# Normalised deformable convolutions, a gated recurrent layer and a top-two expert mixture

A Trainium2 kernel in raw Bass, and a series of changes to it. Each change is traced through the code, then its result is given.

The kernel puts images 0–3 on partitions 0–63 and images 4–7 on partitions 64–127, and runs four normalisations, each followed by a residual block. The two deformable convolutions build bilinear sampling matrices on VectorE, transpose them on PE into a ring of banks 3–5, copy them out on ScalarE and accumulate the sampled taps in `bank[6]`. The recurrent layer walks 16 rows of 16 steps: PE adds the `lv` product to gate sums prepared one row ahead in banks 0–3, ScalarE and VectorE update the cell and `hr`, and each finished row is copied into `hup` and added to `xs`. The mixture evaluates all eight experts with the `w13` weights split into bf16 parts and accumulates each output scaled by its gate. Every engine has its own instruction stream, and counting semaphores, some with a starting credit, order the sharing between them.

## The inputs

The reference program's inputs, by name, type and shape:

~~~text
x: float32 [8, 64, 16, 16]
L0_conv_w_off: float32 [27, 64, 3, 3]
L0_conv_b_off: float32 [27]
L0_conv_w: float32 [64, 64, 3, 3]
L0_conv_b: float32 [64]
L0_conv_gamma: float32 [64]
L0_conv_beta: float32 [64]
L0_conv_run_mean: float32 [64]
L0_conv_run_var: float32 [64]
L0_ffn_U_i: float32 [64, 64]
L0_ffn_V_i: float32 [64, 64]
L0_ffn_b_i: float32 [64]
L0_ffn_U_f: float32 [64, 64]
L0_ffn_V_f: float32 [64, 64]
L0_ffn_b_f: float32 [64]
L0_ffn_U_c: float32 [64, 64]
L0_ffn_V_c: float32 [64, 64]
L0_ffn_b_c: float32 [64]
L0_ffn_U_o: float32 [64, 64]
L0_ffn_V_o: float32 [64, 64]
L0_ffn_b_o: float32 [64]
L1_conv_offset_w: float32 [27, 64, 3, 3]
L1_conv_offset_b: float32 [27]
L1_conv_dcn_w: float32 [64, 64, 3, 3]
L1_ffn_router_w: float32 [8, 64]
L1_ffn_w1: float32 [8, 682, 64]
L1_ffn_w2: float32 [8, 64, 682]
L1_ffn_w3: float32 [8, 682, 64]
~~~

## The kernel

This version passes the check below.

~~~python
from contextlib import ExitStack
import concourse.bass as bass
from concourse import mybir
F32 = mybir.dt.float32
BF16 = mybir.dt.bfloat16
ALU = mybir.AluOpType
ACT = mybir.ActivationFunctionType
AX = mybir.AxisListType
B, C, H, W = 8, 64, 16, 16
T = H * W
BQ = B // 2
COLS = BQ * T
P = 2 * C
TAPS = 9
OFF = 3 * TAPS
PW = W + 2
PADN = PW * PW
NP = 6
KG = 3
MATS = 2 * TAPS * 2
TG = 4
NG = MATS // TG
LAG = 2
RING = 3
SLOTS = 2 * W
E = 8
HID = 682
HT = -(-HID // 128)
HP = HT * 128
NCH = 4
CH = B * T // NCH
JJ = CH // 128
def build(nc, x, consts, conv_w, conv_b, sample_w, bn, lstm_u, lstm_v, lstm_b, router, w13, w2, out):
    with ExitStack() as ctx:
        def sb(name, shape, dt=F32):
            return ctx.enter_context(nc.sbuf_tensor(name, shape, dt))
        def sem(name):
            return ctx.enter_context(nc.semaphore(name))
        bank = [ctx.enter_context(nc.psum_tensor(f"bank{i}", [P, 512], F32)) for i in range(8)]
        tent_c = sb("tent_c", [P, 2, 2, TAPS, 16])
        ident = sb("ident", [P, P])
        mean_w = sb("mean_w", [P, P])
        rank_c = sb("rank_c", [P, E])
        xs = sb("xs", [P, COLS])
        xn = sb("xn", [P, COLS + T])
        xc = sb("xc", [P, COLS])
        sq = sb("sq", [P, COLS])
        pad = [sb(f"pad{p}", [P, PADN]) for p in range(2)]
        convw = [sb(f"convw{l}", [P, 2, NP, OFF]) for l in range(2)]
        convb = sb("convb", [OFF, 2])
        samw = [sb(f"samw{l}", [P, 2, TAPS * C]) for l in range(2)]
        bnp = sb("bnp", [P, 6])
        bnw = sb("bnw", [P, 6])
        om = sb("om", [OFF, T])
        omt = [sb(f"omt{p}", [P, 2, OFF]) for p in range(2)]
        sig = [sb(f"sig{p}", [P, 2, TAPS]) for p in range(2)]
        dist = sb("dist", [P, 2, 2 * TAPS, 16])
        ndist = sb("ndist", [P, 2, 2 * TAPS, 16])
        tent = [sb(f"tent{p}", [P, 2, 2 * TAPS, 16]) for p in range(2)]
        tentx = [sb(f"tentx{p}", [P, 2, TAPS, 16]) for p in range(2)]
        st = [sb(f"st{p}", [P, 2, TAPS, 256]) for p in range(2)]
        smat = sb("smat", [P, RING, TG, 128])
        zw = [sb(f"zw{p}", [P, 2, TAPS * C]) for p in range(2)]
        osb = sb("osb", [P, 2, 2, C])
        ores = sb("ores", [P, T])
        lu = sb("lu", [P, 2, 192])
        lv = sb("lv", [C, 192])
        lb = sb("lb", [1, 192])
        ones = sb("ones", [1, 128])
        hr = sb("hr", [C, SLOTS, B])
        gate_i = sb("gate_i", [C, B, 2])
        cell = sb("cell", [C, B, 2])
        tcell = sb("tcell", [C, B])
        cand = sb("cand", [C, B, 2])
        og = sb("og", [C, B])
        hup = sb("hup", [P, 2, BQ, W])
        rw = sb("rw", [P, 2 * E])
        stage = sb("stage", [P, 2, 2 * HP])
        resid = sb("resid", [P, 2 * HP])
        wa = sb("wa", [P, E, 2 * HP], BF16)
        wb = sb("wb", [P, E, 2 * HP], BF16)
        wc = sb("wc", [P, E, 2 * HP], BF16)
        w2s = sb("w2s", [P, E, HT, C])
        def over(t, at, shape, dt=F32):
            n = 1
            for s in shape[1:]:
                n *= s
            flat = t.rearrange("p a b c -> p (a b c)")
            if dt == BF16:
                return flat[:, at:at + n // 2].bitcast(BF16)
            return flat[:, at:at + n]
        epsc = sb("epsc", [P, 2])
        st0, st1 = st[0][:, :, :, :], st[1][:, :, :, :]
        r12 = over(st0, 0, [P, 2 * COLS], BF16)
        r13 = over(st0, 1024, [P, 2 * COLS], BF16)
        x1 = over(st0, 2048, [P, COLS], BF16)
        x2 = over(st0, 2560, [P, COLS], BF16)
        x3 = over(st0, 3072, [P, COLS], BF16)
        acc = over(st1, 0, [P, 1024]).rearrange("p (j h c) -> p j h c", j=8, h=2)
        silu = over(st1, 1024, [P, 1024]).rearrange("p (u n) -> p u n", u=2)
        hid = over(st1, 2048, [P, 1536]).rearrange("p (u n) -> p u n", u=3)
        gt = over(st1, 3584, [P, 1024]).rearrange("p (k g e) -> p k g e", k=8, e=E)
        spare = smat[:, :, :, :].rearrange("p a b c -> p (a b c)")
        small = spare[:, 0:128].rearrange("p (k g) -> p k g", k=8)
        g1 = spare[:, 128:256].rearrange("p (j h e) -> p j h e", j=8, h=2)
        ge = spare[:, 256:272].rearrange("p (j h) -> p j h", j=8)
        S = {}
        def s(name):
            if name not in S:
                S[name] = sem(name)
            return S[name]
        for l in range(2):
            for n in ("pad_main", "pad_shift", "conv_done", "om_sb", "omt_ps", "omt_sb", "z_ps", "z_act",
                      "z_dve", "sig", "tent", "st_ready", "tr_done", "tr_copied", "sz_done",
                      "dist", "ndist", "tents", "osb", "out_ps", "out_sb", "res"):
                s(f"c{l}_{n}")
        for l in range(4):
            for n in ("mean", "xc", "sq", "var", "sd", "rs", "xn"):
                s(f"n{l}_{n}")
        for n in ("ld_const", "ld_x", "ld_conv", "ld_lstm", "ld_w2", "zero", "bn_a", "bn_d", "g_a", "g_b", "split_up", "tick", "tick_d", "g_c", "m_ge", "m_sm", "stage_in0", "stage_in1",
                  "split", "split_done", "l_x", "l_gi", "l_o", "l_act", "l_oact", "l_c", "l_tc", "l_h", "l_hc",
                  "l_up", "l_res", "l_init", "m_parts", "m_rep", "m_log", "m_max", "m_exp", "m_g", "m_acc0",
                  "m_h", "m_silu", "m_hid", "m_y", "m_acc", "m_tr", "m_out", "st_out"):
            s(n)
        def pixels(t, p0, p1, b4):
            return t[p0:p1, bass.ts(b4, T)]
        block = ctx.enter_context(nc.Block())
        @block.sync
        def _(sp):
            sp.dma_start(xs[0:C, :].rearrange("c (b t) -> c b t", b=BQ), x[0]).then_inc(s("ld_x"), 16)
            sp.dma_start(xs[C:P, :].rearrange("c (b t) -> c b t", b=BQ), x[1]).then_inc(s("ld_x"), 16)
            sp.dma_start(mean_w[:, :], consts[:, 0:P]).then_inc(s("ld_const"), 16)
            sp.dma_start(ident[:, :], consts[:, P:2 * P]).then_inc(s("ld_const"), 16)
            sp.dma_start(rank_c[:, :], consts[:, 2 * P:2 * P + E]).then_inc(s("ld_const"), 16)
            sp.dma_start(tent_c[:, :, :, :, :].rearrange("p a b c d -> p (a b c d)"),
                         consts[:, 2 * P + E:]).then_inc(s("ld_const"), 16)
            def load_expert(e, q):
                for hf in range(2):
                    sp.dma_start(stage[hf * C:hf * C + C, q, :], w13[e]).then_inc(s(f"stage_in{q}"), 16)
            load_expert(0, 0)
            load_expert(1, 1)
            with sp.Fori(1, E // 2) as i:
                for q in range(2):
                    sp.wait_ge(s("split"), 2 * i + q - 1)
                    load_expert(2 * i + q, q)
            for q in range(2):
                sp.wait_ge(s("m_out"), q + 1)
                for hf in range(2):
                    sp.dma_start(out[hf][:, 2 * q:2 * q + 2, :],
                                 xs[hf * C:hf * C + C, q * 512:q * 512 + 512]
                                 .rearrange("c (b t) -> c b t", b=2)).then_inc(s("st_out"), 16)
            sp.wait_ge(s("st_out"), 64)
        @block.tensor
        def _(pe):
            def norm(l, ready):
                for wait_sem, v in ready:
                    pe.wait_ge(s(wait_sem), v)
                for j in range(2):
                    nc.tensor.matmul(bank[j][:, :], mean_w[:, :], xs[:, j * 512:j * 512 + 512],
                                     start=True, stop=True).then_inc(s(f"n{l}_mean"), 1)
                for j in range(2):
                    pe.wait_ge(s(f"n{l}_sq"), j + 1)
                    nc.tensor.matmul(bank[2 + j][:, :], mean_w[:, :], sq[:, j * 512:j * 512 + 512],
                                     start=True, stop=True).then_inc(s(f"n{l}_var"), 1)
            def conv(l):
                c = f"c{l}_"
                pe.sem_inc(s(c + "tr_done"), 1 + NG)
                pe.sem_inc(s(c + "sz_done"), 1)
                pe.sem_inc(s(c + "out_ps"), 1)
                def offsets(m, p):
                    pe.wait_ge(s(c + "pad_main"), 2 * m + 2)
                    pe.wait_ge(s(c + "pad_shift"), m + 1)
                    pe.wait_ge(s(c + "omt_sb"), m)
                    img = pad[p][:, :].rearrange("p (y x) -> p y x", x=PW)
                    for j in range(NP):
                        ky, kx = j // 2, 2 * (j % 2)
                        mm = nc.tensor.matmul(bank[0][0:OFF, 0:T], convw[l][:, p, j, :],
                                              img[:, ky:ky + H, kx:kx + W], start=(j == 0), stop=(j == NP - 1))
                    mm.then_inc(s(c + "conv_done"), 1)
                    def taps(half):
                        pe.wait_ge(s(c + "z_act"), 2 * m + half)
                        pe.wait_ge(s(c + "z_dve"), 2 * m + half)
                        src = sq[:, p * T + half * 128:p * T + half * 128 + 128]
                        for j in range(2):
                            mm = nc.tensor.matmul(bank[1 + j][:, 0:288], src,
                                                  samw[l][:, p, j * 288:j * 288 + 288], start=True, stop=True)
                            mm.then_inc(s(c + "z_ps"), 1)
                    taps(0)
                    pe.wait_ge(s("ld_const"), 64)
                    pe.wait_ge(s(c + "om_sb"), m + 1)
                    for t in range(2):
                        mm = nc.tensor.transpose(bank[0][:, 256 + t * OFF:256 + (t + 1) * OFF],
                                                 om[:, t * 128:t * 128 + 128], ident[0:OFF, 0:OFF])
                    mm.then_inc(s(c + "omt_ps"), 1)
                    taps(1)
                def sample(m, p):
                    for g in range(NG + LAG):
                        if g < NG:
                            last = TG * g + TG - 1
                            pe.wait_ge(s(c + "st_ready"), 1 + 6 * m + last // (2 * KG) + 1)
                            if g >= RING:
                                pe.wait_ge(s(c + "tr_copied"), 1 + NG * m + g - RING + 1)
                            else:
                                pe.wait_ge(s(c + "tr_copied"), 1 + NG * m)
                            for k in range(TG):
                                t, tap, half = (TG * g + k) // 18, (TG * g + k) % 18 // 2, k % 2
                                mm = nc.tensor.transpose(bank[3 + g % RING][:, k * 128:k * 128 + 128],
                                                         st[p][:, t, tap, half * 128:half * 128 + 128], ident[:, :])
                            mm.then_inc(s(c + "tr_done"), 1)
                        if g >= LAG:
                            h = g - LAG
                            pe.wait_ge(s(c + "tr_copied"), 1 + NG * m + h + 1)
                            if h == 0:
                                pe.wait_ge(s(c + "z_act"), 2 * m + 2)
                                pe.wait_ge(s(c + "z_dve"), 2 * m + 2)
                            for k in range(TG):
                                a = TG * h + k
                                t, tap, half = a // 18, a % 18 // 2, k % 2
                                mm = nc.tensor.matmul(bank[6][:, (2 * p + t) * C:(2 * p + t + 1) * C],
                                                      smat[:, h % RING, k, :],
                                                      zw[p][:, half, tap * C:tap * C + C],
                                                      start=(p == 0 and a == 0), stop=(a % 18 == 17),
                                                      skip_group_check=True)
                            mm.then_inc(s(c + "sz_done"), 1)
                def turn(i):
                    pe.wait_ge(s(c + "osb"), i + 1)
                    pe.wait_ge(s(c + "out_sb"), 1 + i)
                    for t in range(2):
                        mm = nc.tensor.transpose(bank[7][:, t * 128:t * 128 + 128],
                                                 osb[:, t, :, :].rearrange("p h c -> p (h c)"), ident[:, :])
                    mm.then_inc(s(c + "out_ps"), 1)
                def pair(i, last):
                    offsets(2 * i + 1, 1)
                    sample(2 * i, 0)
                    if not last:
                        offsets(2 * i + 2, 0)
                    sample(2 * i + 1, 1)
                    turn(i)
                offsets(0, 0)
                with pe.Fori(0, BQ - 1) as i:
                    pair(i, False)
                pair(BQ - 1, True)
            pe.wait_ge(s("ld_const"), 64)
            norm(0, [("ld_x", 32)])
            pe.wait_ge(s("ld_conv"), 16 * 5)
            pe.wait_ge(s("n0_xn"), 2)
            conv(0)
            norm(1, [("c0_res", 1 + BQ)])
            pe.wait_ge(s("ld_lstm"), 16 * 3)
            pe.wait_ge(s("n1_xn"), 2)
            pe.wait_ge(s("l_init"), 4)
            def gates_x(r, q):
                for (bk, lo, m) in ((bank[q], 0, 128), (bank[2 + q], 128, C)):
                    nc.tensor.matmul(bk[0:m, 0:128], lb[:, lo:lo + m], ones[:, :],
                                     start=True, stop=False, skip_group_check=True)
                    for hf in range(2):
                        rhs = xn[:, bass.ds(r * W, COLS)].rearrange("p (b t) -> p b t", b=BQ)[:, :, 0:W]
                        nc.tensor.matmul(bk[0:m, hf * C:hf * C + C], lu[:, hf, lo:lo + m], rhs,
                                         start=False, stop=False, skip_group_check=True)
            gates_x(0, 0)
            with pe.Fori(0, H // 2) as i:
                for q in range(2):
                    for t in range(W):
                        slot = q * W + t
                        pe.wait_ge(s("l_h"), SLOTS * i + slot + 1)
                        prev = hr[:, (slot - 1) % SLOTS, :]
                        gi = bank[q][:, 0:128].rearrange("p (b t) -> p t b", t=W)[:, t, :]
                        go = bank[2 + q][0:C, 0:128].rearrange("p (b t) -> p t b", t=W)[:, t, :]
                        nc.tensor.matmul(gi, lv[:, 0:128], prev, start=False, stop=True,
                                         skip_group_check=True).then_inc(s("l_gi"), 1)
                        nc.tensor.matmul(go, lv[:, 128:192], prev, start=False, stop=True,
                                         skip_group_check=True).then_inc(s("l_o"), 1)
                        if t == 4:
                            gates_x(2 * i + q + 1, 1 - q)
            pe.wait_ge(s("ld_w2"), 48)
            norm(2, [("l_res", H + 2)])
            pe.wait_ge(s("n2_xn"), 2)
            conv(1)
            norm(3, [("c1_res", 1 + BQ)])
            pe.wait_ge(s("n3_xn"), 2)
            for j in range(8):
                mm = nc.tensor.matmul(bank[6][:, j * 16:j * 16 + 16], xn[:, j * 128:j * 128 + 128], rw[:, :],
                                      start=(j == 0), stop=True, skip_group_check=True)
            mm.then_inc(s("m_log"), 1)
            pe.wait_ge(s("m_rep"), 8)
            pe.wait_ge(s("split_done"), 1 + E)
            pe.wait_ge(s("split_up"), E)
            pe.wait_ge(s("ld_w2"), 48)
            U = NCH * HT
            with pe.Fori(0, E) as e:
                for u in range(U + 1):
                    if u < U:
                        ch, t = u // HT, u % HT
                        tok = slice(ch * CH, ch * CH + CH)
                        if u >= 2:
                            pe.wait_ge(s("m_hid"), 1 + U * e + u - 1)
                        else:
                            pe.wait_ge(s("m_hid"), 1 + U * e)
                        for k in range(2):
                            col = k * HP + t * 128
                            bk = bank[2 * k + u % 2]
                            nc.tensor.matmul(bk[:, :], wa[:, e, col:col + 128], r12[:, tok], start=True, stop=False)
                            nc.tensor.matmul(bk[:, :], wb[:, e, col:col + 128], r12[:, tok], start=False, stop=False)
                            mm = nc.tensor.matmul(bk[:, :], wc[:, e, col:col + 128], r13[:, tok],
                                                  start=False, stop=True)
                            mm.then_inc(s("m_h"), 1)
                    if u >= 1:
                        v = u - 1
                        ch, t = v // HT, v % HT
                        pe.wait_ge(s("m_hid"), 1 + U * e + v + 1)
                        if t == 0:
                            if ch >= 2:
                                pe.wait_ge(s("m_acc"), 1 + NCH * e + ch - 1)
                            else:
                                pe.wait_ge(s("m_acc"), 1 + NCH * e)
                        for j in range(JJ):
                            mm = nc.tensor.matmul(bank[4 + ch % 2][:, j * C:j * C + C],
                                                  hid[:, v % 3, j * 128:j * 128 + 128], w2s[:, e, t, :],
                                                  start=(t == 0 and j == 0), stop=(t == HT - 1),
                                                  skip_group_check=True)
                        if t == HT - 1:
                            mm.then_inc(s("m_y"), 1)
            pe.wait_ge(s("m_acc"), 1 + NCH * E)
            for j in range(8):
                mm = nc.tensor.transpose(bank[6 + j // 4][:, j % 4 * 128:j % 4 * 128 + 128],
                                         acc[:, j, :, :].rearrange("p h c -> p (h c)"), ident[:, :])
                if j % 4 == 3:
                    mm.then_inc(s("m_tr"), 1)
        @block.scalar
        def _(act):
            act.dma_start(convw[0][:, :, :, :], conv_w[0]).then_inc(s("ld_conv"), 16)
            act.dma_start(convb[:, :], conv_b).then_inc(s("ld_conv"), 16)
            act.dma_start(samw[0][:, :, :], sample_w[0]).then_inc(s("ld_conv"), 16)
            act.dma_start(bnp[:, :], bn).then_inc(s("ld_conv"), 16)
            act.dma_start(convw[1][:, :, :, :], conv_w[1]).then_inc(s("ld_conv"), 16)
            act.dma_start(samw[1][:, :, :], sample_w[1]).then_inc(s("ld_w2"), 16)
            act.dma_start(lu[:, :, :], lstm_u).then_inc(s("ld_lstm"), 16)
            act.dma_start(lv[:, :], lstm_v).then_inc(s("ld_lstm"), 16)
            act.dma_start(lb[:, :], lstm_b).then_inc(s("ld_lstm"), 16)
            act.dma_start(rw[:, :], router).then_inc(s("ld_w2"), 16)
            act.dma_start(w2s[:, :, :, :], w2).then_inc(s("ld_w2"), 16)
            def norm(l, eps):
                for j in range(2):
                    col = slice(j * 512, j * 512 + 512)
                    act.wait_ge(s(f"n{l}_xc"), j + 1)
                    nc.scalar.activation(sq[:, col], xc[:, col], ACT.Square).then_inc(s(f"n{l}_sq"), 1)
                for j in range(2):
                    col = slice(j * 512, j * 512 + 512)
                    act.wait_ge(s(f"n{l}_var"), j + 1)
                    nc.scalar.activation(sq[:, col], bank[2 + j][:, :], ACT.Sqrt,
                                         bias=epsc[:, eps:eps + 1]).then_inc(s(f"n{l}_sd"), 1)
            def conv(l):
                c = f"c{l}_"
                act.sem_inc(s(c + "tr_copied"), 1)
                act.sem_inc(s(c + "out_sb"), 1)
                def shift(m, p, b4):
                    if not (isinstance(m, int) and m == 0):
                        act.wait_ge(s(c + "z_ps"), 4 * (m - 1))
                    act.wait_ge(s(c + "pad_main"), 2 * m + 1)
                    dst = pad[p][C * (1 - p):C * (1 - p) + C, :].rearrange("c (y x) -> c y x", x=PW)
                    nc.scalar.copy(dst[:, 1:1 + H, 0:W],
                                   pixels(xn, C * p, C * p + C, b4).rearrange("c (y x) -> c y x", x=W))\
                        .then_inc(s(c + "pad_shift"), 1)
                def offsets(m, p, b4_next, more=True):
                    act.wait_ge(s(c + "conv_done"), m + 1)
                    nc.scalar.activation(om[:, :], bank[0][0:OFF, 0:T], ACT.Identity,
                                         bias=convb[:, l:l + 1]).then_inc(s(c + "om_sb"), 1)
                    act.wait_ge(s(c + "z_ps"), 4 * m + 1)
                    nc.scalar.copy(zw[p][:, 0, 0:288], bank[1][:, 0:288]).then_inc(s(c + "z_act"), 1)
                    if not (isinstance(m, int) and m == 0):
                        act.wait_ge(s(c + "tent"), 1 + m - 1)
                    act.wait_ge(s(c + "omt_ps"), m + 1)
                    nc.scalar.copy(omt[p][:, :, :].rearrange("p t k -> p (t k)"), bank[0][:, 256:256 + 2 * OFF])\
                        .then_inc(s(c + "omt_sb"), 1)
                    act.wait_ge(s(c + "z_ps"), 4 * m + 3)
                    nc.scalar.copy(zw[p][:, 1, 0:288], bank[1][:, 0:288]).then_inc(s(c + "z_act"), 1)
                    act.wait_ge(s(c + "omt_sb"), m + 1)
                    nc.scalar.activation(sig[p][:, :, :], omt[p][:, :, 2 * TAPS:OFF], ACT.Sigmoid)\
                        .then_inc(s(c + "sig"), 1)
                    if more:
                        shift(m + 1, 1 - p, b4_next)
                def copies(m, p):
                    for g in range(NG):
                        act.wait_ge(s(c + "tr_done"), 1 + NG * (m + 1) + g + 1)
                        act.wait_ge(s(c + "sz_done"), 1 + NG * m + max(g - RING + 1, 0))
                        nc.scalar.copy(smat[:, g % RING, :, :].rearrange("p k n -> p (k n)"),
                                       bank[3 + g % RING][:, :]).then_inc(s(c + "tr_copied"), 1)
                def result(i):
                    act.wait_ge(s(c + "sz_done"), 1 + NG * (2 * i + 2))
                    act.wait_ge(s(c + "out_ps"), 1 + i)
                    nc.scalar.copy(osb[:, :, :, :].rearrange("p t h c -> p h t c"),
                                   bank[6][:, 0:256].rearrange("p (h t c) -> p h t c", h=2, t=2))\
                        .then_inc(s(c + "osb"), 1)
                    act.wait_ge(s(c + "out_ps"), 1 + i + 1)
                    act.wait_ge(s(c + "res"), 1 + i)
                    if l == 0:
                        nc.scalar.activation(ores[:, :], bank[7][:, 0:T], ACT.Relu, scale=bnw[:, 2:3],
                                             bias=bnw[:, 4:5]).then_inc(s(c + "out_sb"), 1)
                    else:
                        nc.scalar.copy(ores[:, :], bank[7][:, 0:T]).then_inc(s(c + "out_sb"), 1)
                def pair(i, last):
                    offsets(2 * i + 1, 1, i + 1, not last)
                    copies(2 * i, 0)
                    if not last:
                        offsets(2 * i + 2, 0, i + 1)
                    copies(2 * i + 1, 1)
                    result(i)
                act.wait_ge(s(f"n{2 * l}_xn"), 2)
                act.wait_ge(s("zero"), 2)
                shift(0, 0, 0)
                offsets(0, 0, 0)
                with act.Fori(0, BQ - 1) as i:
                    pair(i, False)
                pair(BQ - 1, True)
            act.wait_ge(s("zero"), 4)
            norm(0, 0)
            act.wait_ge(s("ld_conv"), 16 * 5)
            nc.scalar.activation(bnw[:, 0:1], bnp[:, 3:4], ACT.Sqrt, bias=epsc[:, 1:2]).then_inc(s("bn_a"), 1)
            act.wait_ge(s("bn_d"), 5)
            conv(0)
            norm(1, 1)
            act.wait_ge(s("l_init"), 4)
            with act.Fori(0, H // 2) as i:
                for q in range(2):
                    for t in range(W):
                        slot = q * W + t
                        gates = bank[q][:, 0:128].rearrange("p (b t) -> p t b", t=W)[:, t, :]
                        gate_o = bank[2 + q][0:C, 0:128].rearrange("p (b t) -> p t b", t=W)[:, t, :]
                        act.wait_ge(s("l_gi"), SLOTS * i + slot + 1)
                        nc.scalar.activation(cand[:, :, 0], gates[0:C, :], ACT.Tanh).then_inc(s("l_act"), 1)
                        nc.scalar.activation(gate_i[:, :, 1],
                                             gates[C:P, :], ACT.Sigmoid).then_inc(s("l_act"), 1)
                        act.wait_ge(s("l_o"), SLOTS * i + slot + 1)
                        nc.scalar.activation(og[:, :], gate_o, ACT.Sigmoid).then_inc(s("l_oact"), 1)
                        act.wait_ge(s("l_c"), SLOTS * i + slot + 1)
                        nc.scalar.activation(tcell[:, :], cell[:, :, 1], ACT.Tanh).then_inc(s("l_tc"), 1)
                    act.wait_ge(s("l_h"), SLOTS * i + (q + 1) * W + 1)
                    for hf in range(2):
                        nc.scalar.copy(hup[C * hf:C * hf + C, q, :, :],
                                       hr[:, q * W:q * W + W, BQ * hf:BQ * hf + BQ].rearrange("p t b -> p b t"))\
                            .then_inc(s("l_up"), 1)
            norm(2, 0)
            conv(1)
            norm(3, 1)
            act.wait_ge(s("m_max"), 2)
            nc.scalar.activation(gt[:, 0, :, :], gt[:, 1, :, :], ACT.Exp).then_inc(s("m_exp"), 1)
            U = NCH * HT
            with act.Fori(0, E) as e:
                for u in range(U):
                    act.wait_ge(s("m_h"), 2 * U * e + 2 * u + 1)
                    nc.scalar.activation(silu[:, u % 2, :], bank[u % 2][:, :], ACT.Silu)\
                        .then_inc(s("m_silu"), 1)
        @block.gpsimd
        def _(gp):
            for p in range(2):
                nc.gpsimd.memset(pad[p][:, :], 0.0).then_inc(s("zero"), 1)
            nc.gpsimd.memset(epsc[:, 0:1], 1e-6).then_inc(s("zero"), 1)
            nc.gpsimd.memset(epsc[:, 1:2], 1e-5).then_inc(s("zero"), 1)
            def conv(l):
                c = f"c{l}_"
                def split(e, i, q):
                    gp.wait_ge(s(f"stage_in{q}"), 32 * (i + 1))
                    gp.sem_inc(s("tick"), 1)
                    nc.gpsimd.tensor_copy(wa[:, e, :], stage[:, q, :]).then_inc(s("g_a"), 1)
                    gp.wait_ge(s("g_a"), e + 1)
                    gp.wait_ge(s("split_done"), 1 + e)
                    gp.sem_inc(s("tick"), 1)
                    nc.gpsimd.tensor_tensor(resid[:, :], stage[:, q, :], wa[:, e, :], ALU.subtract)\
                        .then_inc(s("split"), 1)
                    gp.wait_ge(s("split"), e + 1)
                    nc.gpsimd.tensor_copy(wb[:, e, :], resid[:, :]).then_inc(s("g_b"), 1)
                    gp.wait_ge(s("g_b"), e + 1)
                    gp.sem_inc(s("tick"), 1)
                    nc.gpsimd.tensor_tensor(wc[0:C, e, :], resid[0:C, :], wb[0:C, e, :], ALU.subtract)\
                        .then_inc(s("split_done"), 1)
                def add(i):
                    gp.wait_ge(s(c + "out_sb"), 1 + i + 1)
                    gp.sem_inc(s("tick"), 1)
                    nc.gpsimd.tensor_tensor(pixels(xs, 0, P, i), pixels(xs, 0, P, i), ores[:, :], ALU.add)\
                        .then_inc(s(c + "res"), 1)
                def pair(i, last):
                    if l == 0:
                        split(2 * i, i, 0)
                        split(2 * i + 1, i, 1)
                    add(i)
                gp.sem_inc(s(c + "res"), 1)
                with gp.Fori(0, BQ - 1) as i:
                    pair(i, False)
                pair(BQ - 1, True)
            gp.sem_inc(s("split_done"), 1)
            conv(0)
            gp.sem_inc(s("l_res"), 2)
            xsv = xs[:, :].rearrange("p (b t) -> p b t", b=BQ)
            with gp.Fori(0, H // 2) as i:
                for q in range(2):
                    row = bass.ds((2 * i + q) * W, W)
                    gp.wait_ge(s("l_up"), 2 * (2 * i + q + 1))
                    gp.sem_inc(s("tick"), 1)
                    nc.gpsimd.tensor_tensor(xsv[:, :, row], xsv[:, :, row], hup[:, q, :, :], ALU.add)\
                        .then_inc(s("l_res"), 1)
            conv(1)
        @block.vector
        def _(dve):
            def norm(l):
                for j in range(2):
                    col = slice(j * 512, j * 512 + 512)
                    dve.wait_ge(s(f"n{l}_mean"), j + 1)
                    nc.vector.tensor_tensor(xc[:, col], xs[:, col], bank[j][:, :], ALU.subtract)\
                        .then_inc(s(f"n{l}_xc"), 1)
                for j in range(2):
                    col = slice(j * 512, j * 512 + 512)
                    dve.wait_ge(s(f"n{l}_sd"), j + 1)
                    nc.vector.reciprocal(sq[:, col], sq[:, col]).then_inc(s(f"n{l}_rs"), 1)
                    dve.wait_ge(s(f"n{l}_rs"), j + 1)
                    nc.vector.tensor_tensor(xn[:, col], xc[:, col], sq[:, col], ALU.mult)\
                        .then_inc(s(f"n{l}_xn"), 1)
            def conv(l):
                c = f"c{l}_"
                def offsets(m, p):
                    dve.wait_ge(s(c + "z_ps"), 4 * m + 2)
                    nc.vector.tensor_copy(zw[p][:, 0, 288:576], bank[2][:, 0:288]).then_inc(s(c + "z_dve"), 1)
                    dve.wait_ge(s(c + "omt_sb"), m + 1)
                    shift = omt[p][:, :, 0:2 * TAPS].unsqueeze(3).broadcast_to([P, 2, 2 * TAPS, 16])
                    nc.vector.tensor_tensor(dist[:, :, :, :], tent_c[:, :, :, :, :].rearrange("p t a k n -> p t (a k) n"),
                                            shift, ALU.add).then_inc(s(c + "dist"), 1)
                    dve.wait_ge(s(c + "dist"), m + 1)
                    nc.vector.scalar_tensor_tensor(out=ndist[:, :, :, :], in0=dist[:, :, :, :], scalar=-1.0,
                                                   in1=dist[:, :, :, :], op0=ALU.mult, op1=ALU.min)\
                        .then_inc(s(c + "ndist"), 1)
                    dve.wait_ge(s(c + "ndist"), m + 1)
                    dve.wait_ge(s(c + "st_ready"), 1 + 6 * m)
                    nc.vector.tensor_scalar(tent[p][:, :, :, :], ndist[:, :, :, :], 1.0, 0.0, ALU.add, ALU.max)\
                        .then_inc(s(c + "tents"), 1)
                    dve.wait_ge(s(c + "z_ps"), 4 * m + 4)
                    nc.vector.tensor_copy(zw[p][:, 1, 288:576], bank[2][:, 0:288]).then_inc(s(c + "z_dve"), 1)
                    dve.wait_ge(s(c + "tents"), m + 1)
                    dve.wait_ge(s(c + "sig"), m + 1)
                    nc.vector.tensor_tensor(tentx[p][:, :, :, :], tent[p][:, :, TAPS:2 * TAPS, :],
                                            sig[p][:, :, :].unsqueeze(3).broadcast_to([P, 2, TAPS, 16]), ALU.mult)\
                        .then_inc(s(c + "tent"), 1)
                def image(m, p, b4):
                    if not (isinstance(m, int) and m < 2):
                        dve.wait_ge(s(c + "z_ps"), 4 * (m - 1))
                        dve.sem_inc(s("tick_d"), 1)
                    nc.vector.tensor_copy(
                        pad[p][:, :].rearrange("c (y x) -> c y x", x=PW)[:, 1:1 + H, 1:1 + W],
                        pixels(xn, 0, P, b4).rearrange("c (y x) -> c y x", x=W)).then_inc(s(c + "pad_main"), 1)
                    nc.vector.tensor_copy(sq[:, p * T:p * T + T], pixels(xn, 0, P, b4))\
                        .then_inc(s(c + "pad_main"), 1)
                def outer(m, p):
                    dve.wait_ge(s(c + "tent"), 1 + m + 1)
                    dve.wait_ge(s(c + "tr_done"), 1 + NG * m)
                    for t in range(2):
                        for k in range(0, TAPS, KG):
                            ty = tent[p][:, t, k:k + KG, :].unsqueeze(3).broadcast_to([P, KG, 16, 16])
                            tx = tentx[p][:, t, k:k + KG, :].unsqueeze(2).broadcast_to([P, KG, 16, 16])
                            nc.vector.tensor_tensor(
                                st[p][:, t, k:k + KG, :].rearrange("p k (y x) -> p k y x", x=16), ty, tx, ALU.mult)\
                                .then_inc(s(c + "st_ready"), 1)
                def upper(e):
                    dve.wait_ge(s("g_a"), e + 1)
                    nc.vector.tensor_copy(wc[C:P, e, :], wa[C:P, e, :]).then_inc(s("split_up"), 1)
                dve.sem_inc(s(c + "tent"), 1)
                dve.sem_inc(s(c + "st_ready"), 1)
                dve.wait_ge(s(f"n{2 * l}_xn"), 2)
                dve.wait_ge(s("zero"), 2)
                image(0, 0, 0)
                image(1, 1, 0)
                def batch(m, p, b4_next):
                    offsets(m, p)
                    if b4_next is not None:
                        image(m + 2, p, b4_next)
                    outer(m, p)
                    if l == 0:
                        upper(m)
                with dve.Fori(0, BQ - 1) as i:
                    for p in range(2):
                        batch(2 * i + p, p, i + 1)
                for p in range(2):
                    batch(B - 2 + p, p, None)
            norm(0)
            dve.wait_ge(s("bn_a"), 1)
            nc.vector.reciprocal(bnw[:, 1:2], bnw[:, 0:1]).then_inc(s("bn_d"), 1)
            dve.wait_ge(s("bn_d"), 1)
            nc.vector.tensor_tensor(bnw[:, 2:3], bnw[:, 1:2], bnp[:, 0:1], ALU.mult).then_inc(s("bn_d"), 1)
            nc.vector.tensor_tensor(bnw[:, 3:4], bnp[:, 4:5], bnp[:, 2:3], ALU.subtract).then_inc(s("bn_d"), 1)
            dve.wait_ge(s("bn_d"), 3)
            nc.vector.tensor_tensor(bnw[:, 5:6], bnw[:, 3:4], bnw[:, 2:3], ALU.mult).then_inc(s("bn_d"), 1)
            dve.wait_ge(s("bn_d"), 4)
            nc.vector.tensor_tensor(bnw[:, 4:5], bnw[:, 5:6], bnp[:, 1:2], ALU.add).then_inc(s("bn_d"), 1)
            dve.wait_ge(s("ld_const"), 64)
            conv(0)
            norm(1)
            nc.vector.memset(hr[:, SLOTS - 1, :], 0.0).then_inc(s("l_init"), 1)
            nc.vector.memset(gate_i[:, :, :], 0.0).then_inc(s("l_init"), 1)
            nc.vector.memset(cell[:, :, :], 0.0).then_inc(s("l_init"), 1)
            nc.vector.memset(ones[:, :], 1.0).then_inc(s("l_init"), 1)
            nc.vector.memset(xn[:, COLS:COLS + T], 0.0).then_inc(s("l_h"), 1)
            dve.wait_ge(s("l_init"), 4)
            with dve.Fori(0, H // 2) as i:
                for q in range(2):
                    dve.wait_ge(s("l_res"), 1 + 2 * i + q)
                    for t in range(W):
                        slot = q * W + t
                        step = SLOTS * i + slot
                        dve.wait_ge(s("l_h"), step + 1)
                        nc.vector.tensor_tensor(cand[:, :, 1], hr[:, (slot - 1) % SLOTS, :],
                                                cell[:, :, 1], ALU.mult).then_inc(s("l_hc"), 1)
                        dve.wait_ge(s("l_act"), 2 * step + 2)
                        dve.wait_ge(s("l_hc"), step + 1)
                        nc.vector.tensor_tensor_scan(cell[:, :, :].rearrange("p b k -> p (b k)"),
                                                     gate_i[:, :, :].rearrange("p b k -> p (b k)"),
                                                     cand[:, :, :].rearrange("p b k -> p (b k)"), 0.0,
                                                     ALU.mult, ALU.add).then_inc(s("l_c"), 1)
                        dve.wait_ge(s("l_oact"), step + 1)
                        dve.wait_ge(s("l_tc"), step + 1)
                        nc.vector.tensor_tensor(hr[:, slot, :], og[:, :], tcell[:, :], ALU.mult)\
                            .then_inc(s("l_h"), 1)
            norm(2)
            conv(1)
            dve.sem_inc(s("m_hid"), 1)
            dve.sem_inc(s("m_acc"), 1)
            norm(3)
            dve.wait_ge(s("n3_xn"), 2)
            nc.vector.tensor_copy(x1, xn[:, 0:COLS]).then_inc(s("m_parts"), 1)
            dve.wait_ge(s("m_parts"), 1)
            nc.vector.tensor_tensor(xc[:, :], xn[:, 0:COLS], x1, ALU.subtract).then_inc(s("m_parts"), 1)
            dve.wait_ge(s("m_parts"), 2)
            nc.vector.tensor_copy(x2, xc[:, :]).then_inc(s("m_parts"), 1)
            dve.wait_ge(s("m_parts"), 3)
            nc.vector.tensor_tensor(x3, xc[:, :], x2, ALU.subtract).then_inc(s("m_parts"), 1)
            dve.wait_ge(s("m_parts"), 4)
            for hf in range(2):
                tok = slice(hf * COLS, hf * COLS + COLS)
                src = slice(hf * C, hf * C + C)
                for dst, lo, part in ((r12, 0, x1), (r12, C, x2), (r13, 0, x1), (r13, C, x3)):
                    nc.vector.tensor_copy(dst[lo:lo + C, tok], part[src, :]).then_inc(s("m_rep"), 1)
            def col(k):
                return gt[:, k, :, :]
            def wide(a):
                return a.unsqueeze(2).broadcast_to([P, 16, E])
            red = [small[:, k, :] for k in range(8)]
            sm = [0]
            def note(ins):
                sm[0] += 1
                ins.then_inc(s("m_sm"), 1)
                dve.wait_ge(s("m_sm"), sm[0])
            rank = rank_c[:, :].unsqueeze(1).broadcast_to([P, 16, E])
            dve.wait_ge(s("m_log"), 1)
            logits = bank[6][:, 0:128].rearrange("p (g e) -> p g e", e=E)
            nc.vector.reduce_max(red[0], logits, AX.X).then_inc(s("m_max"), 1)
            dve.wait_ge(s("m_max"), 1)
            nc.vector.tensor_tensor(col(1), logits, wide(red[0]), ALU.subtract).then_inc(s("m_max"), 1)
            dve.wait_ge(s("m_exp"), 1)
            note(nc.vector.reduce_sum(red[1], col(0), AX.X))
            note(nc.vector.reciprocal(red[2], red[1]))
            note(nc.vector.tensor_tensor(col(2), col(0), wide(red[2]), ALU.mult))
            note(nc.vector.reduce_max(red[3], col(2), AX.X))
            note(nc.vector.tensor_tensor(col(3), col(2), wide(red[3]), ALU.is_equal))
            note(nc.vector.tensor_tensor(col(4), col(3), rank, ALU.mult))
            note(nc.vector.reduce_max(red[4], col(4), AX.X))
            note(nc.vector.tensor_tensor(col(5), col(4), wide(red[4]), ALU.is_equal))
            note(nc.vector.scalar_tensor_tensor(out=col(6), in0=col(5), scalar=-2.0, in1=col(2),
                                                op0=ALU.mult, op1=ALU.add))
            note(nc.vector.reduce_max(red[5], col(6), AX.X))
            note(nc.vector.tensor_tensor(col(3), col(6), wide(red[5]), ALU.is_equal))
            note(nc.vector.tensor_tensor(col(4), col(3), rank, ALU.mult))
            note(nc.vector.reduce_max(red[4], col(4), AX.X))
            note(nc.vector.tensor_tensor(col(7), col(4), wide(red[4]), ALU.is_equal))
            note(nc.vector.scalar_tensor_tensor(out=red[6], in0=red[3], scalar=1e-9, in1=red[5],
                                                op0=ALU.add, op1=ALU.add))
            note(nc.vector.reciprocal(red[7], red[6]))
            note(nc.vector.tensor_tensor(col(5), col(5), wide(red[3]), ALU.mult))
            note(nc.vector.tensor_tensor(col(7), col(7), wide(red[5]), ALU.mult))
            note(nc.vector.tensor_tensor(col(5), col(5), col(7), ALU.add))
            note(nc.vector.tensor_tensor(g1[:, :, :, :].rearrange("p j h e -> p (j h) e"), col(5),
                                         wide(red[7]), ALU.mult))
            note(nc.vector.memset(acc, 0.0))
            U = NCH * HT
            with dve.Fori(0, E) as e:
                dve.wait_ge(s("m_acc"), 1 + NCH * e)
                nc.vector.tensor_copy(ge[:, :, :].unsqueeze(3), g1[:, :, :, bass.ds(e, 1)]).then_inc(s("m_ge"), 1)
                dve.wait_ge(s("m_ge"), e + 1)
                def gather(ch):
                    dve.wait_ge(s("m_y"), NCH * e + ch + 1)
                    dve.wait_ge(s("m_acc"), 1 + NCH * e + ch)
                    for jj in range(JJ):
                        j, hf = ch % 2 * JJ + jj, ch // 2
                        mm = nc.vector.scalar_tensor_tensor(
                            out=acc[:, j, hf, :], in0=bank[4 + ch % 2][:, jj * C:jj * C + C],
                            scalar=ge[:, j, hf:hf + 1], in1=acc[:, j, hf, :], op0=ALU.mult, op1=ALU.add)
                    mm.then_inc(s("m_acc"), 1)
                for u in range(U):
                    dve.wait_ge(s("m_silu"), U * e + u + 1)
                    dve.wait_ge(s("m_h"), 2 * U * e + 2 * u + 2)
                    nc.vector.tensor_tensor(hid[:, u % 3, :], silu[:, u % 2, :], bank[2 + u % 2][:, :],
                                            ALU.mult).then_inc(s("m_hid"), 1)
                    if u % HT == 0 and u > 0:
                        gather(u // HT - 1)
                gather(NCH - 1)
            for q in range(2):
                dve.wait_ge(s("m_tr"), q + 1)
                nc.vector.tensor_tensor(xs[:, q * 512:q * 512 + 512], xs[:, q * 512:q * 512 + 512],
                                        bank[6 + q][:, :], ALU.add).then_inc(s("m_out"), 1)
def kernel(**inputs):
    import numpy as np
    import concourse.bacc as bacc
    from concourse.bass_utils import run_bass_kernel_spmd
    a = {k: np.asarray(v) for k, v in inputs.items()}
    f = np.float32
    q = np.arange(P)
    pos = np.arange(16)
    tap = np.arange(TAPS)
    cy = 8 * np.arange(2)[None, :, None, None] + (q // W)[:, None, None, None] - 1 \
        + (tap // 3)[None, None, :, None] - pos
    cx = 0 * cy + (q % W)[:, None, None, None] - 1 + (tap % 3)[None, None, :, None] - pos
    tents = np.stack([cy, cx], 2).reshape(P, -1)
    mean = np.kron(np.eye(2), np.ones((C, C))) / C
    rank = np.tile(E - np.arange(E), (P, 1))
    consts = np.concatenate([mean, np.eye(P), rank, tents], 1).astype(f)
    def halves(t, fill):
        return np.stack([np.concatenate([t, fill], 0), np.concatenate([fill, t], 0)], 1)
    def conv_weights(w, order):
        w = w[order]
        main = np.stack([w[:, :, ky, kx] for ky in range(3) for kx in (0, 2)], 0)
        zero = np.zeros_like(w[:, :, 0, 0])
        side = np.stack([t for ky in range(3) for t in (w[:, :, ky, 1], zero)], 0)
        return halves(main.transpose(2, 0, 1), side.transpose(2, 0, 1))
    def sample_weights(w):
        t = w.transpose(1, 2, 3, 0).reshape(C, TAPS * C)
        return halves(t, np.zeros_like(t))
    split_yx = list(range(27))
    pairs_yx = list(range(0, 18, 2)) + list(range(1, 18, 2)) + list(range(18, 27))
    conv_w = np.stack([conv_weights(a["L0_conv_w_off"], split_yx), conv_weights(a["L1_conv_offset_w"], pairs_yx)])
    conv_b = np.stack([a["L0_conv_b_off"], a["L1_conv_offset_b"][pairs_yx]], 1)
    sample_w = np.stack([sample_weights(a["L0_conv_w"]), sample_weights(a["L1_conv_dcn_w"])])
    bn = np.stack([a["L0_conv_" + k] for k in ("gamma", "beta", "run_mean", "run_var", "b", "b")], 1)
    bn = np.concatenate([bn, bn], 0)
    gates = ("c", "i", "o")
    u = np.concatenate([a["L0_ffn_U_" + k] for k in gates], 1)
    lstm_u = halves(u, np.zeros_like(u))
    lstm_v = np.concatenate([a["L0_ffn_V_" + k] for k in gates], 1)
    lstm_b = np.concatenate([a["L0_ffn_b_" + k] for k in gates])[None]
    router = np.zeros((P, 2, E), f)
    router[:C, 0], router[C:, 1] = a["L1_ffn_router_w"].T, a["L1_ffn_router_w"].T
    w13 = np.zeros((E, C, 2, HP), f)
    w13[:, :, 0, :HID] = a["L1_ffn_w1"].transpose(0, 2, 1)
    w13[:, :, 1, :HID] = a["L1_ffn_w3"].transpose(0, 2, 1)
    w2 = np.zeros((E, HP, C), f)
    w2[:, :HID] = a["L1_ffn_w2"].transpose(0, 2, 1)
    w2 = w2.reshape(E, HT, 128, C).transpose(2, 0, 1, 3)
    arrays = dict(x=a["x"], consts=consts, conv_w=conv_w, conv_b=conv_b, sample_w=sample_w, bn=bn,
                  lstm_u=lstm_u, lstm_v=lstm_v, lstm_b=lstm_b, router=router.reshape(P, 2 * E),
                  w13=w13.reshape(E, C, 2 * HP), w2=w2)
    arrays = {k: np.ascontiguousarray(v) for k, v in arrays.items()}
    nc = bacc.Bacc("TRN2", target_bir_lowering=False, num_devices=1)
    dram = {k: nc.dram_tensor(k, v.shape, F32, kind="ExternalInput").ap() for k, v in arrays.items()}
    out = nc.dram_tensor("out", (B, C, H, W), F32, kind="ExternalOutput").ap()
    split = lambda t: t.rearrange("(h b) c y x -> h c b (y x)", h=2)
    build(nc, split(dram["x"]), *[dram[k] for k in list(arrays)[1:]], split(out))
    r = run_bass_kernel_spmd(nc, [arrays], core_ids=[0])
    return r.results[0]["out"]
~~~

## The check

Each version is built for the chip and then run in the instruction-level simulator with its race detector on. The run must end, and the outputs must be finite and agree with the reference within bounds. A version can fail by a data race (a PSUM bank conflict among them), a semaphore race, a deadlock, NaN or inf, wrong values, a read of memory that it has not written, or a refusal by the build. The simulator fills memory that was never written with NaN and refuses most reads of bytes that still belong to an earlier tile.

## Change 1, to the kernel above

~~~diff
--- before.py
+++ after.py
@@ -249,15 +249,18 @@
             pe.wait_ge(s("ld_lstm"), 16 * 3)
             pe.wait_ge(s("n1_xn"), 2)
             pe.wait_ge(s("l_init"), 4)
-            def gates_x(r, q):
-                for (bk, lo, m) in ((bank[q], 0, 128), (bank[2 + q], 128, C)):
+            def gates_x(r, q, k):
+                bk, lo, m = ((bank[q], 0, 128), (bank[2 + q], 128, C))[k // 3]
+                if k % 3 == 0:
                     nc.tensor.matmul(bk[0:m, 0:128], lb[:, lo:lo + m], ones[:, :],
                                      start=True, stop=False, skip_group_check=True)
-                    for hf in range(2):
-                        rhs = xn[:, bass.ds(r * W, COLS)].rearrange("p (b t) -> p b t", b=BQ)[:, :, 0:W]
-                        nc.tensor.matmul(bk[0:m, hf * C:hf * C + C], lu[:, hf, lo:lo + m], rhs,
-                                         start=False, stop=False, skip_group_check=True)
-            gates_x(0, 0)
+                else:
+                    hf = k % 3 - 1
+                    rhs = xn[:, bass.ds(r * W, COLS)].rearrange("p (b t) -> p b t", b=BQ)[:, :, 0:W]
+                    nc.tensor.matmul(bk[0:m, hf * C:hf * C + C], lu[:, hf, lo:lo + m], rhs,
+                                     start=False, stop=False, skip_group_check=True)
+            for k in range(6):
+                gates_x(0, 0, k)
             with pe.Fori(0, H // 2) as i:
                 for q in range(2):
                     for t in range(W):
@@ -270,8 +273,8 @@
                                          skip_group_check=True).then_inc(s("l_gi"), 1)
                         nc.tensor.matmul(go, lv[:, 128:192], prev, start=False, stop=True,
                                          skip_group_check=True).then_inc(s("l_o"), 1)
-                        if t == 4:
-                            gates_x(2 * i + q + 1, 1 - q)
+                        if 4 <= t < 10:
+                            gates_x(2 * i + q + 1, 1 - q, t - 4)
             pe.wait_ge(s("ld_w2"), 48)
             norm(2, [("l_res", H + 2)])
             pe.wait_ge(s("n2_xn"), 2)
@@ -434,11 +437,6 @@
                         nc.scalar.activation(og[:, :], gate_o, ACT.Sigmoid).then_inc(s("l_oact"), 1)
                         act.wait_ge(s("l_c"), SLOTS * i + slot + 1)
                         nc.scalar.activation(tcell[:, :], cell[:, :, 1], ACT.Tanh).then_inc(s("l_tc"), 1)
-                    act.wait_ge(s("l_h"), SLOTS * i + (q + 1) * W + 1)
-                    for hf in range(2):
-                        nc.scalar.copy(hup[C * hf:C * hf + C, q, :, :],
-                                       hr[:, q * W:q * W + W, BQ * hf:BQ * hf + BQ].rearrange("p t b -> p b t"))\
-                            .then_inc(s("l_up"), 1)
             norm(2, 0)
             conv(1)
             norm(3, 1)
@@ -494,6 +492,13 @@
             with gp.Fori(0, H // 2) as i:
                 for q in range(2):
                     row = bass.ds((2 * i + q) * W, W)
+                    gp.wait_ge(s("l_res"), 2 * i + q + 2)
+                    gp.wait_ge(s("l_h"), SLOTS * i + (q + 1) * W + 1)
+                    gp.sem_inc(s("tick"), 1)
+                    for hf in range(2):
+                        nc.gpsimd.tensor_copy(hup[C * hf:C * hf + C, q, :, :],
+                                              hr[:, q * W:q * W + W, BQ * hf:BQ * hf + BQ].rearrange("p t b -> p b t"))\
+                            .then_inc(s("l_up"), 1)
                     gp.wait_ge(s("l_up"), 2 * (2 * i + q + 1))
                     gp.sem_inc(s("tick"), 1)
                     nc.gpsimd.tensor_tensor(xsv[:, :, row], xsv[:, :, row], hup[:, q, :, :], ALU.add)\
~~~

The change spreads the six matmuls of `gates_x` over steps 4 to 9 of each row, and moves the copies from `hr` into `hup` from ScalarE to GpSimd behind waits on `l_res` and `l_h`. Two things are to be checked: whether all six pieces reach their banks between the old row's last read and the new row's first `lv` matmul, and whether every rewrite of `hup` follows its last reader.

`gates_x(2 * i + q + 1, 1 - q, t - 4)` writes `bank[1 - q]` for pieces 0–2 and `bank[3 - q]` for pieces 3–5. ScalarE last read these at step 15 of the previous row, raising `l_act` and `l_oact`. VectorE waits for both before that step's product into `hr`, which raises `l_h`. PE waits on `l_h` each step, so by `t` = 4 the reads are over. The `lv` matmuls in between address `bank[q]` and `bank[2 + q]`. Matmuls complete in program order (the Trainium skill, "TensorE: Matmul & The Clock Gate"), so all six pieces precede the next row's step 0.

For row r = 2i + q, `l_res` holds a credit of 2 plus 1 per add. Waiting for r + 2 therefore means that rows 0 to r − 1 are added, including row r − 2, the last reader of `hup[:, q]`. `l_h` at 16(r + 1) + 1 covers the row's sixteen slots, and `l_up` at 2(r + 1) counts both copies before the add. VectorE's wait for `l_res` at r + 1 keeps `hr` until add r − 2, which follows its copies.

Verdict: it passes the check.

Result: the version passed the check.

## Change 2, on top of change 1

~~~diff
--- before.py
+++ after.py
@@ -492,7 +492,6 @@
             with gp.Fori(0, H // 2) as i:
                 for q in range(2):
                     row = bass.ds((2 * i + q) * W, W)
-                    gp.wait_ge(s("l_res"), 2 * i + q + 2)
                     gp.wait_ge(s("l_h"), SLOTS * i + (q + 1) * W + 1)
                     gp.sem_inc(s("tick"), 1)
                     for hf in range(2):
~~~

The change removes GpSimd's wait on `l_res` ahead of the two copies from `hr` into `hup`, leaving the wait on `l_h`. Two things are to be checked: whether the add that read `hup[:, q]` two rows earlier has finished before `tensor_copy` rewrites that half, and whether `l_up` reaches `2 * (2 * i + q + 1)` only when both copies of the current row have landed.

VectorE starts row r = 2i + q behind `dve.wait_ge(s("l_res"), 1 + 2 * i + q)`. With the credit of 2, that value means r − 1 finished adds, rows 0 to r − 2. GpSimd's `l_h` wait needs all sixteen steps of row r, so it inherits this, and the add that read `hup[:, q]` is over. `l_up` gains two per row, so 2(r + 1) needs both copies of row r. Both places hold.

The add of row r − 1 is not covered. At r = 1 the credit alone meets VectorE's threshold of 2, so row 0's add need not have finished when row 1's copies issue. That add writes `xs` on 128 partitions, core 4 taking 64–79. The `hf` = 1 copy reads `hr` on partitions 0–63 and writes `hup` on 64–127, so core 0 writes 64–79.

Consecutive Pool instructions are no barrier between cores (the Trainium skill, "GPSIMD Engine Reference"). The bytes differ, but two cores can write one group of 16 partitions at once, an unordered hazard on the Pool engine.

Verdict: it fails with a data race.

Result: the version failed with a data race.

~~~text
RaceCondition: Serialization hazard (Pool instruction with Q7 core 4 writing SBUF partitions 64-79 then Pool instruction with Q7 core 0 writing SBUF partitions 64-79): the earlier instruction is Pool instruction #50 and engine Pool is only synchronized with Pool instructions through #49 when the current instruction issues; two Q7 cores both reading, or both writing, the same 16 SBUF partitions at the same time can corrupt data and hang the Pool engine (seen on trn2 hardware). Make the Pool engine wait for the earlier instruction's completion before it issues the current one.
Earlier instruction:
I-3245 :  PL TensorTensor out=[dt.float32@xs_set:R[Pool_tmp_3250][[1024, 128], [256, 4], [1, 16]]] in=[dt.float32@xs_set:R[Pool_tmp_3250][[1024, 128], [256, 4], [1, 16]], dt.float32@hup_set:[[128, 128], [1, 64]]] op=AluOpType.add  update:S[l_res]++1
[cut]
~~~

## Change 3, to the kernel above

~~~diff
--- before.py
+++ after.py
@@ -494,6 +494,12 @@
             with gp.Fori(0, H // 2) as i:
                 for q in range(2):
                     row = bass.ds((2 * i + q) * W, W)
+                    gp.wait_ge(s("l_h"), SLOTS * i + (q + 1) * W + 1)
+                    gp.sem_inc(s("tick"), 1)
+                    for hf in range(2):
+                        nc.gpsimd.tensor_copy(hup[C * hf:C * hf + C, q, :, :],
+                                              hr[:, q * W:q * W + W, BQ * hf:BQ * hf + BQ].rearrange("p t b -> p b t"))\
+                            .then_inc(s("l_up"), 1)
                     gp.wait_ge(s("l_up"), 2 * (2 * i + q + 1))
                     gp.sem_inc(s("tick"), 1)
                     nc.gpsimd.tensor_tensor(xsv[:, :, row], xsv[:, :, row], hup[:, q, :, :], ALU.add)\
~~~

The change adds to GpSimd's row loop two copies from `hr` into `hup`, each incrementing `l_up`, while ScalarE's copies stay in place. Two things are to be checked: whether all writes to `hup[:, q]` are ordered against each other and against the add that reads it, and whether `l_up` at `2 * (2 * i + q + 1)` means that every copy of that row is complete.

ScalarE's copies for row r = 2i + q follow `act.wait_ge(s("l_h"), SLOTS * i + (q + 1) * W + 1)`. GpSimd's new copies follow a wait on the same semaphore for the same value, and both pairs write `hup[C * hf:C * hf + C, q, :, :]`. The row's last `hr` product releases both engines together. ScalarE's copies signal through `l_up`, and GpSimd waits on `l_up` for that row only after issuing its own copies. At row 0, `hf` = 0, `nc.scalar.copy` and `nc.gpsimd.tensor_copy` therefore both write partitions 0–63 of `hup[:, 0]`, in either order. The two carry equal values, so this pair alone would leave the same bytes on a chip; the check still counts unordered writes as a race.

`l_up` now gains four per row, while the add waits for 2(r + 1). At row 0 any two of the four copies suffice, and at row 1 the four from row 0 already do. The add can then read `hup` with copies outstanding. This second fault comes later, since row 0's copies are issued ahead of its add.

Verdict: it fails with a data race.

Result: the version failed with a data race.

~~~text
RaceCondition: Single-core race (core 0)
WRITE(hup) without proper synchronization with prior op WRITE(hup) which is Activation instruction #213, but this WRITE is only synchronized with Activation instructions through #212.
Prior Instruction I-2561 : ACT TensorCopy wait:S[l_h]>=R[Activation_tmp_2558] out=[dt.float32@hup_set:[[128, 64], [1, 64]]] in=[dt.float32@hr_set:[[256, 64], [1, 4], [8, 16]]]  update:S[l_up]++1
Current Instruction I-3243 :  PL TensorCopy out=[dt.float32@hup_set:[[128, 64], [1, 64]]] in=[dt.float32@hr_set:[[256, 64], [1, 4], [8, 16]]]  update:S[l_up]++1
~~~

## Change 4, to the kernel above

~~~diff
--- before.py
+++ after.py
@@ -428,12 +428,14 @@
                         gate_o = bank[2 + q][0:C, 0:128].rearrange("p (b t) -> p t b", t=W)[:, t, :]
                         act.wait_ge(s("l_gi"), SLOTS * i + slot + 1)
                         nc.scalar.activation(cand[:, :, 0], gates[0:C, :], ACT.Tanh).then_inc(s("l_act"), 1)
-                        nc.scalar.activation(gate_i[:, :, 1],
+                        nc.scalar.activation(bank[4][0:C, 0:16].rearrange("p (b k) -> p b k", k=2)[:, :, 1],
                                              gates[C:P, :], ACT.Sigmoid).then_inc(s("l_act"), 1)
                         act.wait_ge(s("l_o"), SLOTS * i + slot + 1)
                         nc.scalar.activation(og[:, :], gate_o, ACT.Sigmoid).then_inc(s("l_oact"), 1)
                         act.wait_ge(s("l_c"), SLOTS * i + slot + 1)
-                        nc.scalar.activation(tcell[:, :], cell[:, :, 1], ACT.Tanh).then_inc(s("l_tc"), 1)
+                        nc.scalar.activation(bank[6][0:C, 0:B],
+                                             bank[5][0:C, 0:16].rearrange("p (b k) -> p b k", k=2)[:, :, 1],
+                                             ACT.Tanh).then_inc(s("l_tc"), 1)
                     act.wait_ge(s("l_h"), SLOTS * i + (q + 1) * W + 1)
                     for hf in range(2):
                         nc.scalar.copy(hup[C * hf:C * hf + C, q, :, :],
@@ -528,7 +530,8 @@
                                                    in1=dist[:, :, :, :], op0=ALU.mult, op1=ALU.min)\
                         .then_inc(s(c + "ndist"), 1)
                     dve.wait_ge(s(c + "ndist"), m + 1)
-                    dve.wait_ge(s(c + "st_ready"), 1 + 6 * m)
+                    if not (isinstance(m, int) and m == 0):
+                        dve.wait_ge(s(c + "st_ready"), 1 + 6 * (m - 1))
                     nc.vector.tensor_scalar(tent[p][:, :, :, :], ndist[:, :, :, :], 1.0, 0.0, ALU.add, ALU.max)\
                         .then_inc(s(c + "tents"), 1)
                     dve.wait_ge(s(c + "z_ps"), 4 * m + 4)
@@ -560,24 +563,29 @@
                 def upper(e):
                     dve.wait_ge(s("g_a"), e + 1)
                     nc.vector.tensor_copy(wc[C:P, e, :], wa[C:P, e, :]).then_inc(s("split_up"), 1)
+                def pair(i, last):
+                    offsets(2 * i + 1, 1)
+                    if not last:
+                        image(2 * i + 2, 0, i + 1)
+                    outer(2 * i, 0)
+                    if l == 0:
+                        upper(2 * i)
+                    if not last:
+                        offsets(2 * i + 2, 0)
+                        image(2 * i + 3, 1, i + 1)
+                    outer(2 * i + 1, 1)
+                    if l == 0:
+                        upper(2 * i + 1)
                 dve.sem_inc(s(c + "tent"), 1)
                 dve.sem_inc(s(c + "st_ready"), 1)
                 dve.wait_ge(s(f"n{2 * l}_xn"), 2)
                 dve.wait_ge(s("zero"), 2)
                 image(0, 0, 0)
                 image(1, 1, 0)
-                def batch(m, p, b4_next):
-                    offsets(m, p)
-                    if b4_next is not None:
-                        image(m + 2, p, b4_next)
-                    outer(m, p)
-                    if l == 0:
-                        upper(m)
+                offsets(0, 0)
                 with dve.Fori(0, BQ - 1) as i:
-                    for p in range(2):
-                        batch(2 * i + p, p, i + 1)
-                for p in range(2):
-                    batch(B - 2 + p, p, None)
+                    pair(i, False)
+                pair(BQ - 1, True)
             norm(0)
             dve.wait_ge(s("bn_a"), 1)
             nc.vector.reciprocal(bnw[:, 1:2], bnw[:, 0:1]).then_inc(s("bn_d"), 1)
@@ -591,9 +599,11 @@
             dve.wait_ge(s("ld_const"), 64)
             conv(0)
             norm(1)
+            pairs = lambda b: bank[b][0:C, 0:16]
+            dve.wait_ge(s("c0_out_sb"), 1 + BQ)
             nc.vector.memset(hr[:, SLOTS - 1, :], 0.0).then_inc(s("l_init"), 1)
-            nc.vector.memset(gate_i[:, :, :], 0.0).then_inc(s("l_init"), 1)
-            nc.vector.memset(cell[:, :, :], 0.0).then_inc(s("l_init"), 1)
+            nc.vector.memset(pairs(4), 0.0).then_inc(s("l_init"), 1)
+            nc.vector.memset(pairs(5), 0.0).then_inc(s("l_init"), 1)
             nc.vector.memset(ones[:, :], 1.0).then_inc(s("l_init"), 1)
             nc.vector.memset(xn[:, COLS:COLS + T], 0.0).then_inc(s("l_h"), 1)
             dve.wait_ge(s("l_init"), 4)
@@ -605,16 +615,16 @@
                         step = SLOTS * i + slot
                         dve.wait_ge(s("l_h"), step + 1)
                         nc.vector.tensor_tensor(cand[:, :, 1], hr[:, (slot - 1) % SLOTS, :],
-                                                cell[:, :, 1], ALU.mult).then_inc(s("l_hc"), 1)
+                                                pairs(5).rearrange("p (b k) -> p b k", k=2)[:, :, 1],
+                                                ALU.mult).then_inc(s("l_hc"), 1)
                         dve.wait_ge(s("l_act"), 2 * step + 2)
                         dve.wait_ge(s("l_hc"), step + 1)
-                        nc.vector.tensor_tensor_scan(cell[:, :, :].rearrange("p b k -> p (b k)"),
-                                                     gate_i[:, :, :].rearrange("p b k -> p (b k)"),
+                        nc.vector.tensor_tensor_scan(pairs(5), pairs(4),
                                                      cand[:, :, :].rearrange("p b k -> p (b k)"), 0.0,
                                                      ALU.mult, ALU.add).then_inc(s("l_c"), 1)
                         dve.wait_ge(s("l_oact"), step + 1)
                         dve.wait_ge(s("l_tc"), step + 1)
-                        nc.vector.tensor_tensor(hr[:, slot, :], og[:, :], tcell[:, :], ALU.mult)\
+                        nc.vector.tensor_tensor(hr[:, slot, :], og[:, :], bank[6][0:C, 0:B], ALU.mult)\
                             .then_inc(s("l_h"), 1)
             norm(2)
             conv(1)
~~~

The change moves the LSTM's `gate_i`, `cell` and `tcell` data into `bank[4]`, `bank[5]` and `bank[6]`, and runs VectorE's `offsets` one batch ahead of `outer` with a lower `st_ready` threshold. Two things are to be checked: whether `outer` has finished reading `tent[p]` before `offsets` rewrites it, and whether ScalarE and VectorE accesses to each of these banks are ordered, including after `conv(0)`.

VectorE issues `offsets(m, p)` before `outer(m - 1, 1 - p)` and after outers 0 to m − 2. `st_ready` has a credit of 1 and gains 6 per `outer`: two `t` by three groups of `k`. The value 1 + 6(m − 1) means that `outer(m - 2, p)`, the last reader of `tent[p]` and `tentx[p]`, is complete. It counts only outers already issued, and at m = 1 the credit meets it.

`c0_out_sb` at 5 means the fourth `ores` is written, behind `sz_done`, `osb` and `out_ps`, so `conv(0)` has left banks 4–6 before the memsets. Within a step, `l_act` orders the `Sigmoid` into `bank[4]` before the scan, `l_c` orders the scan into `bank[5]` before `Tanh`, and `l_tc` orders `Tanh` into `bank[6]` before the product. The product raises `l_h`, which gates PE, whose `l_gi` gates ScalarE's next step. Each VectorE instruction of the step has at most one PSUM input, the limit in the Trainium skill, "PSUM — Partial Sum Buffer". PE's `norm(2)` waits for `l_res` at 18, behind the last `l_h`, so `conv(1)` comes after.

Verdict: it passes the check.

Result: the version passed the check.

## Change 5, to the kernel above

~~~diff
--- before.py
+++ after.py
@@ -433,7 +433,9 @@
                         act.wait_ge(s("l_o"), SLOTS * i + slot + 1)
                         nc.scalar.activation(og[:, :], gate_o, ACT.Sigmoid).then_inc(s("l_oact"), 1)
                         act.wait_ge(s("l_c"), SLOTS * i + slot + 1)
-                        nc.scalar.activation(tcell[:, :], cell[:, :, 1], ACT.Tanh).then_inc(s("l_tc"), 1)
+                        nc.scalar.activation(bank[6][0:C, 0:B],
+                                             bank[5][0:C, 0:16].rearrange("p (b k) -> p b k", k=2)[:, :, 1],
+                                             ACT.Tanh).then_inc(s("l_tc"), 1)
                     act.wait_ge(s("l_h"), SLOTS * i + (q + 1) * W + 1)
                     for hf in range(2):
                         nc.scalar.copy(hup[C * hf:C * hf + C, q, :, :],
~~~

The change makes ScalarE's second `Tanh` of each LSTM step read from `bank[5]` and write to `bank[6]`, in place of `cell` and `tcell`; VectorE's code is unchanged. Two things are to be checked: whether `bank[5]` holds the cell state of the current step when ScalarE reads it, and whether `tcell` holds that step's result when VectorE multiplies it by `og`.

ScalarE's `Tanh` follows `act.wait_ge(s("l_c"), SLOTS * i + slot + 1)`, and `l_c` is raised by VectorE's `tensor_tensor_scan`, which still writes `cell`. `bank[5]` was last written in `conv(0)`: `bank[3 + g % RING]` with `g % RING` = 2 receives four transposes of 128 columns, filling all 512. The read therefore finds written memory, but it holds sampling-matrix values and not the cell state. That first fault goes only into `bank[6]`, while VectorE's step still takes its operand from SBUF, so it stops nothing.

VectorE then waits for `l_tc` and computes `hr[:, slot, :]` from `og[:, :]` and `tcell[:, :]`. The redirected `Tanh` still raises `l_tc`, so the wait passes. `tcell` stood in three lines: its allocation, the `Tanh` that the diff rewrites, and this product. With the middle one gone, the buffer is allocated and read but not written. At `i` = 0, `q` = 0, `t` = 0 the product reads 64 partitions of 8 fp32 values that were never written.

Verdict: it reads memory that it has not written, or goes out of bounds.

Result: the version read memory that it had not written, or went out of bounds.

~~~text
RuntimeError: Attempt to read data for sbuf tensor tcell (id: 48) accessed memory that's uninitialized
~~~
